# A change to a kernel

A Trainium2 kernel in raw Bass. Each change is traced through the code before it is run; then its result is given, and at the end why.

## The inputs

From the reference program:

~~~python
kernel_name = 'mk_adj_resnorm_d2_adj_r2_35a902'
_drawn_inputs = setup_inputs
def setup_inputs(seed: int=0):
    np.random.seed(seed)
    _w = jnp.asarray
    def _rec_inputs():
        import jax
        import jax.numpy as jnp
        _gk = jax.random.key(seed)
        x = 7.22e-05 + 1 * jax.random.normal(jax.random.fold_in(_gk, 1), (4096, 256), jnp.float32)
        _w = (1.0 + jnp.arange(4096, dtype=jnp.float32)) ** (-0.5)
        _w = _w / _w.mean()
        _pij = jnp.clip(0.00390625 * _w[:, None] * _w[None, :], 0.0, 1.0)
        _a = jax.random.uniform(jax.random.fold_in(_gk, 2), (4096, 4096)) < _pij
        _a = jnp.logical_or(_a, jnp.eye(4096, dtype=bool))
        _af = _a.astype(jnp.float32)
        _af = _af * jax.random.uniform(jax.random.fold_in(_gk, 3), (4096, 4096), jnp.float32, 0.05, 1)
        adj = _af
        return (x, adj)
    x, adj = _rec_inputs()
    def _L0_gnn_setup():
        import jax, jax.numpy as jnp
        import numpy as np
        N = 8192
        F_IN = 256
        F_OUT = 256
        key = jax.random.key(seed)
        k = jax.random.split(key, 6)
        h = jax.random.normal(k[0], (N, F_IN), dtype=jnp.float32)
        adj = jax.random.uniform(k[1], (N, N), dtype=jnp.float32)
        W_neigh = jax.random.normal(k[2], (F_OUT, F_IN), dtype=jnp.float32) * (1.0 / np.sqrt(F_IN))
        b_neigh = jax.random.normal(k[3], (F_OUT,), dtype=jnp.float32) * 0.01
        W_self = jax.random.normal(k[4], (F_OUT, F_IN), dtype=jnp.float32) * (1.0 / np.sqrt(F_IN))
        b_self = jax.random.normal(k[5], (F_OUT,), dtype=jnp.float32) * 0.01
        return {'h': h, 'adj': adj, 'W_neigh': W_neigh, 'b_neigh': b_neigh, 'W_self': W_self, 'b_self': b_self}
    _L0_gnn_all = _L0_gnn_setup()
    _L0_gnn_in = {k: v for k, v in _L0_gnn_all.items() if k in ('W_neigh', 'b_neigh', 'W_self', 'b_self')}
    del _L0_gnn_all
    def _L1_gnn_setup():
        import jax, jax.numpy as jnp
        import numpy as np
        N = 4096
        DIN = 256
        DOUT = 256
        key = jax.random.key(seed)
        k1, k2, k3 = jax.random.split(key, 3)
        x = jax.random.normal(k1, (N, DIN), dtype=jnp.float32)
        adj = jax.random.uniform(k2, (N, N), dtype=jnp.float32)
        W = jax.random.normal(k3, (DIN, DOUT), dtype=jnp.float32) * (1.0 / np.sqrt(DIN))
        b = jnp.zeros((DOUT,), dtype=jnp.float32)
        return {'x': x, 'adj': adj, 'W': W, 'b': b}
    _L1_gnn_all = _L1_gnn_setup()
    _L1_gnn_in = {k: v for k, v in _L1_gnn_all.items() if k in ('W', 'b')}
    del _L1_gnn_all
    return {'x': x, 'adj': adj, 'L0_gnn_W_neigh': _L0_gnn_in['W_neigh'], 'L0_gnn_b_neigh': _L0_gnn_in['b_neigh'], 'L0_gnn_W_self': _L0_gnn_in['W_self'], 'L0_gnn_b_self': _L0_gnn_in['b_self'], 'L1_gnn_W': _L1_gnn_in['W'], 'L1_gnn_b': _L1_gnn_in['b']}
def setup_inputs(seed=0):
    import zlib
    import numpy as np
    out = dict(_drawn_inputs(seed))
    spreads = {'L1_gnn_b': (0.0, 0.1)}
    factors = {'L0_gnn_b_neigh': 8.0, 'L0_gnn_b_self': 8.0}
    for name, (base, spread) in spreads.items():
        noise = np.random.default_rng([zlib.crc32(name.encode()), seed]).standard_normal(out[name].shape)
        drawn = base * np.exp(spread * noise) if base else spread * noise
        out[name] = jnp.asarray(drawn.astype(out[name].dtype))
    for name, factor in factors.items():
        out[name] = (out[name] * factor).astype(out[name].dtype)
    return out
~~~

## The kernel

This version passes the check below. Lines that stand in the diff are not repeated here, as marked.

~~~python
import numpy as np
import concourse.bass as bass
from concourse import mybir
from contextlib import ExitStack
N = 4096
F = 256
P = 128
FH = F // P
JT = N // P
IB = 512
NB = N // IB
TB = IB // P
UJ = 2
NU = JT // UJ
UW = UJ * IB
RING = 4
# ... lines 17 to 22 stand in the diff
def build(nc, x_nat, xt_in, adj_in, wn_in, bn_in, ws_in, bs_in, w1_in, b1_in, out):
    f32 = mybir.dt.float32
    f32r = mybir.dt.float32r
    ALU = mybir.AluOpType
    ACT = mybir.ActivationFunctionType
    ctx = ExitStack()
    with ctx:
        def sb(name, shape, dt=f32):
            return ctx.enter_context(nc.sbuf_tensor(name, shape, dt))
        def sem(name):
            return ctx.enter_context(nc.semaphore(name))
        x1_dram = nc.dram_tensor("x1_scratch", [NB, TB, P, F], f32, kind="Internal").ap()
        xs = sb("xs", [P, JT, 2, F], f32r)
        zs = sb("zs", [P, ZOWN, 2, F], f32r)
        raw = sb("raw", [P, RING, UW])
        hi = sb("hi", [P, RING, UW], f32r)
        lo = sb("lo", [P, RING, UW], f32r)
        acc = sb("acc", [P, 2, UW])
        st_hi = sb("st_hi", [P, FH, IB], f32r)
        st_lo = sb("st_lo", [P, FH, IB], f32r)
        xt = sb("xt_sb", [P, FH, IB])
        wn = sb("wn_sb", [P, 2, FH, F], f32r)
        ws = sb("ws_sb", [P, 2, FH, F], f32r)
        w1_hi, w1_lo = xs[:, TB], xs[:, TB + 1]
        res = sb("res", [P, TB, F])
        tt = sb("tt", [P, TB, F])
        bias0 = sb("bias0", [P, F])
        bias1 = sb("bias1", [P, F])
        bias_s = sb("bias_s", [P, F])
        ones = sb("ones", [P, 1])
        marks = sb("marks", [P, 3])
        root_in = sb("root_in", [P, 2 * TB])
        root = sb("root", [P, 2 * TB])
        inv_root = sb("inv_root", [P, 2 * TB])
        newton = sb("newton", [P, 2 * TB])
        rstd = inv_root[:, 0:TB]
        pos = sb("pos", [P, TB])
        rdeg = sb("rdeg", [P, TB])
        d_all = sb("d_all", [P, JT])
        d_cur = sb("d_cur", [P, TB])
        stats = sb("stats", [P, TB, 6])
        mv = sb("mv", [P, TB, 2])
        sums = sb("sums", [P, TB])
        nmean = sb("nmean", [P, TB])
        squares = sb("squares", [P, TB])
        nmr = sb("nmr", [P, TB])
# ... lines 69 to 75 stand in the diff
        tt_stored = sem("tt_stored")
        ones_set = sem("ones_set")
        xh_ready, xl_ready = sem("xh_ready"), sem("xl_ready")
        wh_ready, wl_ready = sem("wh_ready"), sem("wl_ready")
        xth_ready, xtl_ready = sem("xth_ready"), sem("xtl_ready")
        h_ready, l_ready, acc_done = sem("h_ready"), sem("l_ready"), sem("acc_done")
        acc_folded = sem("acc_folded")
        unit_done = sem("unit_done")
        sth_ready, stl_ready = sem("sth_ready"), sem("stl_ready")
        rs_summed, rs_copied = sem("rs_summed"), sem("rs_copied")
        tile_done, tile_read = sem("tile_done"), sem("tile_read")
        root_ready, root_taken = sem("root_ready"), sem("root_taken")
        mean_ready, squares_ready = sem("mean_ready"), sem("squares_ready")
        norm_ready = sem("norm_ready")
        x1_ready, zh_ready, z_ready = sem("x1_ready"), sem("zh_ready"), sem("z_ready")
        half_done, y_ready = sem("half_done"), sem("y_ready")
        dve_chain = sem("dve_chain")
        block = ctx.enter_context(nc.Block())
        def slot(u):
            return u % RING
        def is_last(e):
            return isinstance(e, int) and e == NB - 1
# ... lines 98 to 104 stand in the diff
            return (res, tt)[c % 2][:, :, :]
        def z_tile(t, e):
            if is_last(e):
                return xs[:, t:t + 1]
            return zs[:, bass.ds(e * TB + t, 1)]
        def moving_weight(layer, part, k):
            if layer == 0:
                return wn[:, part, k, :]
            return (w1_lo if part else w1_hi)[:, k, :]
        def stationary(layer, part, jt, f):
            if layer == 0:
                return xs[:, jt, part, f * P:(f + 1) * P]
            src = zs[:, jt] if jt < ZOWN else xs[:, jt - ZOWN]
            return src[:, part, f * P:(f + 1) * P]
        def layers(eng, one_block, last_epilogue):
            for layer in range(2):
                one_block(layer, 0, 0, None if layer == 0 else (0, NB - 1))
                with eng.Fori(1, NB - 1, 2) as b:
                    one_block(layer, b, 1, (layer, b - 1))
                    one_block(layer, b + 1, 0, (layer, b))
                one_block(layer, NB - 1, 1, (layer, NB - 2))
            last_epilogue((1, NB - 1))
        @block.sync
# ... lines 128 to 146 stand in the diff
                sp.dma_start(xt[:, :, :], xt_in[b]).then_inc(xt_full, 16)
            def load_residual(layer, e):
                if layer == 1:
                    sp.wait_ge(tt_stored, (NB + 1) * 16)
                rows = x_nat[e] if layer == 0 else x1_dram[e].rearrange("t p f -> p t f")
                sp.dma_start(res[:, :, :], rows).then_inc(res_full, 16)
            def one_block(layer, b, parity, epi):
# ... lines 154 to 160 stand in the diff
                        else:
                            sp.wait_ge(l_ready, g0 + (u - RING + 1))
                        if layer == 0 or (is_first(b) and u < RING):
                            sp.wait_ge(acc_done, g0 + (u - RING + 1))
                    sp.dma_start(raw[:, slot(u), :], adj_in[b, u]).then_inc(raw_full[slot(u)], 16)
# ... lines 166 to 186 stand in the diff
        def _(pool):
            pool.memset(ones[:, :], 1.0).then_inc(ones_set, 1)
            pool.memset(marks[:, 0:1], 0.0).then_inc(tt_stored, 16)
        @block.scalar
        def _(act):
            def split_hi(dst, src):
                return act.activation(dst, src, ACT.Copy)
            def prologue(b, v):
                if v == xt_unit(b):
                    act.wait_ge(xt_full, (b + 1) * 16)
                    if not is_first(b):
                        act.wait_ge(tile_done, b * TB)
                    split_hi(st_hi[:, :, :], xt[:, :, :]).then_inc(xth_ready, 1)
            def before_unit(n, parity, v):
                if v == 3:
                    act.wait_ge(unit_done, (n + 1) * NU)
                    split_hi(st_hi[:, :, :], ps_main[parity][:, :, :]).then_inc(sth_ready, 1)
            def square_tiles(n, pair):
                act.wait_ge(mean_ready, n * 2 + (pair + 1))
                for t in (2 * pair, 2 * pair + 1):
                    act.activation(ps_epi[:, t, 0:F], tt[:, t, :], ACT.Square, bias=nmean[:, t:t + 1],
                                   accum_out=squares[:, t:t + 1]).then_inc(squares_ready, 1)
            def norm_tile(n, t):
                if t == 0:
                    act.wait_ge(norm_ready, n + 1)
                act.activation(tt[:, t, :], tt[:, t, :], ACT.Identity, bias=nmr[:, t:t + 1],
                               scale=rstd[:, t:t + 1]).then_inc(x1_ready, 1)
            def z_hi(n, e, t):
                act.wait_ge(x1_ready, n * TB + (t + 1))
                act.activation(z_tile(t, e)[:, 0, 0, :], tt[:, t, :], ACT.Copy,
                               scale=d_cur[:, t:t + 1]).then_inc(zh_ready, 1)
            def after_unit(layer, e, v):
                n = e + layer * NB
                if v in (8, 10):
                    square_tiles(n, v // 2 - 4)
                if v == 11:
                    act.wait_ge(root_ready, n + 1)
                    m = 2 * TB if layer == 0 else TB
                    act.activation(root[:, 0:m], root_in[:, 0:m], ACT.Sqrt).then_inc(root_taken, 1)
                if v == 13:
                    norm_tile(n, 0)
                    norm_tile(n, 1)
                    if layer == 0:
                        z_hi(n, e, 0)
                if v == 14:
                    norm_tile(n, 2)
                    norm_tile(n, 3)
                    if layer == 0:
                        z_hi(n, e, 1)
                if v == 15:
                    if layer == 0:
                        z_hi(n, e, 2)
                        z_hi(n, e, 3)
                    act.wait_ge(x1_ready, (n + 1) * TB)
                    dst = (x1_dram if layer == 0 else out)[e]
                    act.dma_start(dst.rearrange("t p f -> p t f"), tt[:, :, :]).then_inc(tt_stored, 16)
            def one_block(layer, b, parity, epi):
                g0 = b * NU + layer * NB * NU
# ... lines 245 to 259 stand in the diff
                            split_hi(ws[:, 0], xt[:, :, F:2 * F]).then_inc(wh_ready, 1)
                    else:
                        before_unit(epi[1] + epi[0] * NB, 1 - parity, u)
                        if layer == 1 and is_first(b) and u == 6:
                            act.wait_ge(w1_full, 16)
                            split_hi(w1_hi, xt[:, :, 0:F]).then_inc(wh_ready, 1)
                    if layer == 0:
                        prologue(b, u)
                    if epi is None and u < WHOLE:
                        continue
                    act.wait_ge(raw_full[slot(u)], (k0 + (u // RING + 1)) * 16)
                    if not (epi is None and u < RING):
                        act.wait_ge(unit_done, g0 + (u - RING + 1))
                    split_hi(hi[:, slot(u), :], raw[:, slot(u), :]).then_inc(h_ready, 1)
# ... lines 274 to 291 stand in the diff
        LINKS = (2 + 2 * TB + 4, 1 + TB + 4)
        @block.vector
        def _(dve):
            links = [0, 0]
            def link(ins):
                links[0] += 1
                return ins.then_inc(dve_chain, 1)
            def linked(but=0):
                dve.wait_ge(dve_chain, links[1] + links[0] - but)
            def split_lo(dst, src, hi_part):
                return dve.tensor_tensor(dst, src, hi_part.bitcast(f32), ALU.subtract)
            def prologue(b, v, p):
                if (v, p) == (xt_unit(b), 1):
                    dve.wait_ge(xth_ready, b + 1)
                    split_lo(st_lo[:, :, :], xt[:, :, :], st_hi[:, :, :]).then_inc(xtl_ready, 1)
            def begin(layer, e):
                links[0], links[1] = 0, e * LINKS[layer] + (NB * LINKS[0] if layer else 0)
            def degrees(e, p):
                sums_of_rows = ps_epi[:, TB - 1, 0:TB]
                if p == 0:
                    dve.wait_ge(rs_summed, e + 1)
                    link(dve.tensor_scalar(rdeg[:, :], sums_of_rows, EPS_DEG, None, ALU.add))
                if p == 1:
                    dve.tensor_scalar(pos[:, :], sums_of_rows, 0.0, None, ALU.is_gt)
                    linked()
                    link(dve.reciprocal(rdeg[:, :], rdeg[:, :]))
                if p == 2:
                    dve.tensor_scalar(root_in[:, TB:2 * TB], sums_of_rows, TINY, None, ALU.max)\
                       .then_inc(rs_copied, 1)
            def scale_product(layer, n, t):
                dve.wait_ge(tile_done, n * TB + (t + 1))
                if t == 0:
                    dve.wait_ge(tt_stored, (n + 1) * 16)
                    linked()
                ins = dve.scalar_tensor_tensor(
                    out=tt[:, t, :], in0=ps_epi[:, t, 0:F], scalar=(rdeg, d_cur)[layer][:, t:t + 1],
                    in1=(bias0, bias1)[layer][:, :], op0=ALU.mult, op1=ALU.add)
                if layer == 0:
                    link(ins)
                else:
                    ins.then_inc(tile_read, 1)
            def add_self(n, t):
                linked()
                dve.tensor_tensor(tt[:, t, :], ps_epi[:, t, F:2 * F], tt[:, t, :], ALU.add)\
                   .then_inc(tile_read, 1)
            def add_residual(n, t):
                if t == 0:
                    dve.wait_ge(res_full, (n + 1) * 16)
                dve.wait_ge(tile_read, n * TB + (t + 1))
                link(dve.scalar_tensor_tensor(out=tt[:, t, :], in0=tt[:, t, :], scalar=0.0, in1=res[:, t, :],
                                              op0=ALU.max, op1=ALU.add, accum_out=sums[:, t:t + 1]))
            def negate_means(pair):
                linked()
                at = slice(2 * pair, 2 * pair + 2)
                dve.tensor_scalar(nmean[:, at], sums[:, at], -1.0 / F, None, ALU.mult).then_inc(mean_ready, 1)
            def root_argument(n):
                dve.wait_ge(squares_ready, (n + 1) * TB)
                dve.tensor_scalar(root_in[:, 0:TB], squares[:, :], 1.0 / F, EPS_NORM, ALU.mult, ALU.add)\
                   .then_inc(root_ready, 1)
            def newton_step(layer, n, step):
                m = 2 * TB if layer == 0 else TB
                r, q, a = inv_root[:, 0:m], newton[:, 0:m], root_in[:, 0:m]
                if step == 0:
                    dve.wait_ge(root_taken, n + 1)
                    link(dve.reciprocal(r, root[:, 0:m]))
                if step == 1:
                    linked()
                    link(dve.scalar_tensor_tensor(out=q, in0=a, scalar=-0.5, in1=r, op0=ALU.mult, op1=ALU.mult))
                if step == 2:
                    linked()
                    link(dve.tensor_tensor(q, q, r, ALU.mult))
                if step == 3:
                    linked()
                    link(dve.scalar_tensor_tensor(out=r, in0=q, scalar=1.5, in1=r, op0=ALU.add, op1=ALU.mult))
            def norm_scales(layer, e):
                linked()
                if layer == 0:
                    r_sum = inv_root[:, TB:2 * TB]
                    dve.tensor_tensor(d_cur[:, :], r_sum, pos[:, :], ALU.mult)
                    dve.tensor_tensor(d_all[:, bass.ds(e * TB, TB)], r_sum, pos[:, :], ALU.mult)
                dve.tensor_tensor(nmr[:, :], nmean[:, :], rstd, ALU.mult).then_inc(norm_ready, 1)
            def z_lo(n, e, t):
                dve.wait_ge(zh_ready, n * TB + (t + 1))
                z = z_tile(t, e)
                dve.scalar_tensor_tensor(out=z[:, 0, 1, :], in0=tt[:, t, :], scalar=d_cur[:, t:t + 1],
                                         in1=z[:, 0, 0, :].bitcast(f32), op0=ALU.mult,
                                         op1=ALU.subtract).then_inc(z_ready, 1)
            def epilogue(layer, e, parity, v, p):
                n = e + layer * NB
                if (v, p) == (0, 0):
                    begin(layer, e)
                if (v, p) == (0, 1) and layer == 0:
                    dve.wait_ge(acc_done, (e + 1) * NU)
                    a = acc[:, parity, :]
                    dve.tensor_tensor(a[:, 0:IB], a[:, 0:IB], a[:, IB:UW], ALU.add).then_inc(acc_folded, 1)
                if (v, p) == (3, 0):
                    dve.wait_ge(sth_ready, n + 1)
                    split_lo(st_lo[:, :, :], ps_main[parity][:, :, :], st_hi[:, :, :]).then_inc(stl_ready, 1)
                if v == 4 and layer == 0:
                    degrees(e, p)
                if (v, p) == (4, 0) and layer == 1:
                    link(dve.tensor_copy(d_cur[:, :], d_all[:, bass.ds(e * TB, TB)]))
                if 5 <= v < 5 + TB:
                    if p == 0:
                        scale_product(layer, n, v - 5)
                    if p == 1 and layer == 0:
                        add_self(n, v - 5)
                    if p == 2:
                        add_residual(n, v - 5)
                if v in (7, 9) and p == 1:
                    negate_means((v - 7) // 2)
                if (v, p) == (11, 0):
                    root_argument(n)
                if (v, p) == (11, 2):
                    newton_step(layer, n, 0)
                if v == 12:
                    newton_step(layer, n, p + 1)
                if (v, p) == (13, 0):
                    norm_scales(layer, e)
                if v == 15 and layer == 0:
                    z_lo(n, e, p)
                    if p == 2:
                        z_lo(n, e, 3)
            def one_block(layer, b, parity, epi):
                g0 = b * NU + layer * NB * NU
                def place(u, p):
                    if epi is not None:
                        epilogue(*epi, 1 - parity, u, p)
                    if layer == 0:
# ... lines 421 to 432 stand in the diff
                        if u == 15:
                            dve.wait_ge(bias_full, 48)
                            dve.tensor_tensor(bias0[:, :], bias0[:, :], bias_s[:, :], ALU.add)
                    elif layer == 1 and is_first(b) and u == 6:
                        dve.wait_ge(wh_ready, 3)
# ... lines 438 to 443 stand in the diff
                        split_lo(lo[:, slot(u), :], raw[:, slot(u), :], hi[:, slot(u), :]).then_inc(l_ready, 1)
                    place(u, 1)
                    if layer == 0:
                        a = acc[:, parity, :]
                        if u == 1:
                            dve.tensor_tensor(a, raw[:, slot(0), :], raw[:, slot(1), :], ALU.add)\
                               .then_inc(acc_done, 2)
                        if u > 1:
                            dve.wait_ge(acc_done, g0 + u)
                            dve.tensor_tensor(a, a, raw[:, slot(u), :], ALU.add).then_inc(acc_done, 1)
                    place(u, 2)
                assert epi is None or links[0] == LINKS[epi[0]], links
            def last_epilogue(epi):
                layer, e = epi
# ... lines 458 to 489 stand in the diff
        def _(pe):
            def product(ps, rows, weight):
                passes = [(st_hi, 0), (st_hi, 1), (st_lo, 0)]
                for k in range(FH):
                    for q, (st, part) in enumerate(passes):
                        last = pe.matmul(ps, st[:, k, rows], weight(part, k),
                                         start=(k == 0 and q == 0), stop=(k == FH - 1 and q == 2))
                return last
            def prologue(b, u):
                t = u - xt_unit(b)
                if 0 <= t < TB:
                    if t == 0:
                        pe.wait_ge(wl_ready, 2)
                        pe.wait_ge(xtl_ready, b + 1)
                    product(ps_epi[:, t, F:2 * F], slice(t * P, (t + 1) * P), lambda part, k: ws[:, part, k, :])
            def epilogue(layer, e, parity, u):
                n = e + layer * NB
                if u == 0 and layer == 0:
                    pe.wait_ge(acc_folded, e + 1)
                    pe.wait_ge(ones_set, 1)
                    for t in range(TB):
                        last = pe.matmul(ps_epi[:, TB - 1, t:t + 1], acc[:, parity, t * P:(t + 1) * P],
                                         ones[:, :], start=True, stop=True)
                    last.then_inc(rs_summed, 1)
                if 1 <= u < 1 + TB:
                    t = u - 1
                    if t == 0:
                        pe.wait_ge(stl_ready, n + 1)
                    if t == TB - 1 and layer == 0:
                        pe.wait_ge(rs_copied, e + 1)
                    product(ps_epi[:, t, 0:F], slice(t * P, (t + 1) * P),
                            lambda part, k: moving_weight(layer, part, k)).then_inc(tile_done, 1)
# ... lines 522 to 571 stand in the diff
    from concourse.bass_utils import run_bass_kernel_spmd
    as_np = np.asarray
    x, adj = as_np(x), as_np(adj)
    def contraction_rows(w):
        return np.ascontiguousarray(w.reshape(FH, P, F).transpose(1, 0, 2))
    arrays = {
        "x_nat": np.ascontiguousarray(x.reshape(NB, TB, P, F).transpose(0, 2, 1, 3)),
        "xt": np.ascontiguousarray(x.T.reshape(FH, P, NB, IB).transpose(2, 1, 0, 3)),
        "adj_t": np.ascontiguousarray(adj.T.reshape(NU, UJ, P, NB, IB).transpose(3, 0, 2, 1, 4))
                   .reshape(NB, NU, P, UW),
        "wn": contraction_rows(as_np(L0_gnn_W_neigh).T),
        "bn": as_np(L0_gnn_b_neigh),
        "ws": contraction_rows(as_np(L0_gnn_W_self).T),
        "bs": as_np(L0_gnn_b_self),
        "w1": contraction_rows(as_np(L1_gnn_W)),
        "b1": as_np(L1_gnn_b),
    }
    nc = bacc.Bacc("TRN2", target_bir_lowering=False, num_devices=1)
    args = [nc.dram_tensor(name, a.shape, mybir.dt.from_np(a.dtype), kind="ExternalInput").ap()
            for name, a in arrays.items()]
    out = nc.dram_tensor("out", (NB, TB, P, F), mybir.dt.float32, kind="ExternalOutput").ap()
    build(nc, *args, out)
    r = run_bass_kernel_spmd(nc, [arrays], core_ids=[0])
    return r.results[0]["out"].reshape(N, F)
~~~

## The check

Each version is built for the chip and then run in the instruction-level simulator with its race detector on. The run must end, and the outputs must be finite and agree with the reference within bounds. A version can fail by a data race, a semaphore race, a deadlock, NaN or inf, wrong values, a read of memory that it has not written, or a refusal by the build. The simulator fills memory that was never written with NaN and refuses most reads of bytes that still belong to an earlier tile. The race detector takes semaphore waits and drains, with what follows from them, as order. Queue order serves between TensorE's matmuls and transposes, except in the row-tile case below; on another engine it does not order a compute instruction's write after an earlier compute instruction's read, whatever the distance. It also counts as data races, when nothing orders them, two engines on one PSUM bank and 32-partition quadrant, reads included; two matmuls from different row tiles of one tiling mode into one bank and quadrant; and two Pool instructions in which different Q7 cores both read or both write the same 16 partitions, the cores being counted from each operand's start partition. A wait on an engine's compute instruction covers its earlier compute instructions. Most reads of SBUF or PSUM bytes last written under another tensor's name are refused, padding included.

## Change 1, to the kernel above

~~~diff
--- before.py
+++ after.py
@@ -17,6 +17,10 @@
 XC = 4
 WHOLE = XC // UJ
 ZOWN = JT - TB
+HB = IB // 2
+HT = TB // 2
+TAIL = NU - RING
+WARM = 7
 EPS_DEG = 1e-5
 EPS_NORM = 1e-5
 TINY = 1e-35
@@ -69,7 +73,9 @@
         ps_main = [ctx.enter_context(nc.psum_tensor(f"ps_main{i}", [P, FH, IB], f32)) for i in range(2)]
         ps_epi = ctx.enter_context(nc.psum_tensor("ps_epi", [P, TB, 2 * F], f32))
         raw_full = [sem(f"raw_full{s}") for s in range(RING)]
-        x_first_full = [sem(f"x_first_full{u}") for u in range(WHOLE)]
+        raw_head = sem("raw_head")
+        x_first_full = [sem(f"x_first_full{i}") for i in range(3)]
+        warm_set = sem("warm_set")
         x_full = [sem(f"x_full{s}") for s in range(2)]
         wn_full, ws_full, w1_full, bias_full = sem("wn_full"), sem("ws_full"), sem("w1_full"), sem("bias_full")
         xt_full, res_full = sem("xt_full"), sem("res_full")
@@ -98,7 +104,7 @@
         def is_first(b):
             return isinstance(b, int) and b == 0
         def xt_unit(b):
-            return 10 if is_first(b) else 9
+            return 11 if is_first(b) else 9
         def x_stage(c):
             if c == 0:
                 return acc[:, 1, :].rearrange("p (t f) -> p t f", t=XC)
@@ -128,19 +134,17 @@
         def _(sp):
             def load_x(c):
                 if c >= 3:
-                    sp.wait_ge(xl_ready, c - 1)
+                    sp.wait_ge(xl_ready, c - 2)
                 sp.dma_start(x_stage(c), x_nat[c]).then_inc(x_full[c % 2], 16)
-            def load_x_first(half):
-                at = slice(half * UJ, (half + 1) * UJ)
-                sp.dma_start(x_stage(0)[:, at, :], x_nat[0, :, at, :]).then_inc(x_first_full[half], 16)
             def load_weights():
                 sp.dma_start(xt[:, :, 0:F], wn_in).then_inc(wn_full, 16)
                 sp.dma_start(xt[:, :, F:2 * F], ws_in).then_inc(ws_full, 16)
+            def load_biases():
                 for dst, src in ((bias0, bn_in), (bias_s, bs_in), (bias1, b1_in)):
                     sp.dma_start(dst[:, :], src.rearrange("(a n) -> a n", a=1).to_broadcast([P, F]))\
                       .then_inc(bias_full, 16)
             def load_xt(b, u):
-                if u != (8 if is_first(b) else 3):
+                if u != (11 if is_first(b) else 3):
                     return
                 if is_first(b):
                     sp.wait_ge(wl_ready, 2)
@@ -154,7 +158,9 @@
                 g0 = b * NU + layer * NB * NU
                 for u in range(NU):
                     if epi is None and u == 0:
-                        load_x_first(0)
+                        sp.dma_start(raw[:, 0, 0:IB], adj_in[0, 0, :, 0:IB]).then_inc(raw_head, 16)
+                        sp.dma_start(raw[:, 0, IB:UW], adj_in[0, 0, :, IB:UW]).then_inc(raw_full[0], 16)
+                        continue
                     if not (epi is None and u < RING):
                         if epi is None and u - RING < WHOLE:
                             sp.wait_ge(unit_done, u - RING + 1)
@@ -166,21 +172,23 @@
                     if layer == 0:
                         load_xt(b, u)
                     if epi is None:
-                        if u == 0:
-                            load_x_first(1)
-                        elif u % 2 == 1 and u < NU - 1:
+                        if u % 2 == 1 and u < NU - 1:
                             load_x((u + 1) // 2)
-                        if u == 4:
+                        if u == 8:
                             load_weights()
+                        if u == 12:
+                            load_biases()
                     elif u == 2:
                         load_residual(*epi)
                         if layer == 1 and is_first(b):
                             sp.dma_start(xt[:, :, 0:F], w1_in).then_inc(w1_full, 16)
             def last_epilogue(epi):
                 load_residual(*epi)
-                for t in range(TB // 2):
-                    sp.wait_ge(y_ready, t + 1)
+                for t in range(HT):
+                    sp.wait_ge(x1_ready, (2 * NB - 1) * TB + t + 1)
                     sp.dma_start(out[NB - 1, t], tt[:, t, :]).then_inc(tt_stored, 16)
+                sp.wait_ge(y_ready, 1)
+                sp.dma_start(out[NB - 1, HT], tt[:, HT, :]).then_inc(tt_stored, 16)
                 sp.wait_ge(tt_stored, (2 * NB + TB) * 16)
             layers(sp, one_block, last_epilogue)
         @block.gpsimd
@@ -245,15 +253,15 @@
                 k0 = b * (NU // RING) + layer * NB * (NU // RING)
                 for u in range(NU):
                     if epi is None:
-                        if u % 2 == 0:
+                        if u % 2 == 0 and u > 0:
                             c = u // 2
-                            if c == 0:
-                                for full in x_first_full:
-                                    act.wait_ge(full, 16)
-                            else:
-                                act.wait_ge(x_full[c % 2], 16 * ((c + 1) // 2))
+                            act.wait_ge(x_full[c % 2], 16 * ((c + 1) // 2))
                             split_hi(xs[:, c * XC:(c + 1) * XC, 0, :], x_stage(c)).then_inc(xh_ready, 1)
-                        if u == 7:
+                        if u == NU - 1:
+                            for full in x_first_full:
+                                act.wait_ge(full, 16)
+                            split_hi(xs[:, 0:XC, 0, :], x_stage(0)).then_inc(xh_ready, 1)
+                        if u == 8:
                             act.wait_ge(wn_full, 16)
                             split_hi(wn[:, 0], xt[:, :, 0:F]).then_inc(wh_ready, 1)
                             act.wait_ge(ws_full, 16)
@@ -274,18 +282,31 @@
                     if epi is not None:
                         after_unit(*epi, u)
             def last_epilogue(epi):
-                for f in range(FH):
-                    act.wait_ge(half_done, f + 1)
-                    split_hi(st_hi[:, f, :], ps_main[1][:, f, :]).then_inc(sth_ready, 1)
-                act.wait_ge(root_ready, 2 * NB)
-                act.activation(root[:, 0:TB], root_in[:, 0:TB], ACT.Sqrt).then_inc(root_taken, 1)
-                act.wait_ge(norm_ready, 2 * NB)
-                for t in range(TB // 2, TB):
+                def stationary_hi(h, f):
+                    act.wait_ge(half_done, h * FH + f + 1)
+                    at = slice(h * HB, (h + 1) * HB)
+                    split_hi(st_hi[:, f, at], ps_main[1][:, f, at]).then_inc(sth_ready, 1)
+                def square_root(h):
+                    act.wait_ge(root_ready, 2 * NB + h)
+                    at = slice(h * HT, (h + 1) * HT)
+                    act.activation(root[:, at], root_in[:, at], ACT.Sqrt).then_inc(root_taken, 1)
+                def normalise(h, t):
+                    act.wait_ge(norm_ready, 2 * NB + h)
                     act.activation(tt[:, t, :], tt[:, t, :], ACT.Identity, bias=nmr[:, t:t + 1],
                                    scale=rstd[:, t:t + 1]).then_inc(x1_ready, 1)
-                for i, t in enumerate(range(TB // 2, TB)):
-                    act.wait_ge(x1_ready, (2 * NB - 1) * TB + i + 1)
-                    act.dma_start(out[NB - 1, t], tt[:, t, :]).then_inc(tt_stored, 16)
+                stationary_hi(0, 0)
+                stationary_hi(0, 1)
+                square_root(0)
+                stationary_hi(1, 0)
+                stationary_hi(1, 1)
+                normalise(0, 0)
+                normalise(0, 1)
+                square_root(1)
+                normalise(1, TB - 1)
+                act.wait_ge(x1_ready, (2 * NB - 1) * TB + HT + 1)
+                act.dma_start(out[NB - 1, TB - 1], tt[:, TB - 1, :]).then_inc(tt_stored, 16)
+            for i, at in enumerate((slice(0, 1), slice(1, 2), slice(2, XC))):
+                act.dma_start(x_stage(0)[:, at, :], x_nat[0, :, at, :]).then_inc(x_first_full[i], 16)
             act.wait_ge(ones_set, 1)
             act.activation(marks[:, 1:2], ones[:, :], ACT.Copy).then_inc(h_ready, WHOLE)
             layers(act, one_block, last_epilogue)
@@ -421,12 +442,15 @@
                         prologue(b, u, p)
                 for u in range(NU):
                     if epi is None:
-                        if u % 2 == 0:
+                        if u % 2 == 0 and u > 0:
                             c = u // 2
                             at = slice(c * XC, (c + 1) * XC)
-                            dve.wait_ge(xh_ready, c + 1)
+                            dve.wait_ge(xh_ready, c)
                             split_lo(xs[:, at, 1, :], x_stage(c), xs[:, at, 0, :]).then_inc(xl_ready, 1)
-                        if u == 7:
+                        if u == NU - 1:
+                            dve.wait_ge(xh_ready, JT // XC)
+                            split_lo(xs[:, 0:XC, 1, :], x_stage(0), xs[:, 0:XC, 0, :]).then_inc(xl_ready, 1)
+                        if u == 8:
                             for i, (w, cols) in enumerate(((wn, slice(0, F)), (ws, slice(F, 2 * F)))):
                                 dve.wait_ge(wh_ready, i + 1)
                                 split_lo(w[:, 1], xt[:, :, cols], w[:, 0]).then_inc(wl_ready, 1)
@@ -438,6 +462,8 @@
                         split_lo(w1_lo, xt[:, :, 0:F], w1_hi).then_inc(wl_ready, 1)
                     place(u, 0)
                     if epi is None and u < WHOLE:
+                        if u == 0:
+                            dve.wait_ge(raw_head, 16)
                         dve.wait_ge(raw_full[slot(u)], 16)
                     else:
                         dve.wait_ge(h_ready, g0 + (u + 1))
@@ -458,32 +484,53 @@
                 n = e + layer * NB
                 begin(layer, e)
                 link(dve.tensor_copy(d_cur[:, :], d_all[:, e * TB:(e + 1) * TB]))
-                for f in range(FH):
-                    dve.wait_ge(sth_ready, n + 1 + f)
-                    split_lo(st_lo[:, f, :], ps_main[1][:, f, :], st_hi[:, f, :]).then_inc(stl_ready, 1)
-                for t in range(TB + 2):
-                    if t < TB:
-                        scale_product(layer, n, t)
-                    if 1 <= t <= TB:
-                        add_residual(n, t - 1)
-                    if t >= 2:
-                        linked(but=1)
-                        link(dve.bn_stats(stats[:, t - 2, :], tt[:, t - 2, :]))
-                linked()
-                for t in range(TB):
-                    last = dve.bn_aggr(mv[:, t, :], stats[:, t, :])
-                link(last)
-                linked()
-                dve.tensor_scalar(root_in[:, 0:TB], mv[:, :, 1], EPS_NORM, None, ALU.add).then_inc(root_ready, 1)
-                for step in range(4):
-                    newton_step(layer, n, step)
-                linked()
-                dve.scalar_tensor_tensor(out=nmr[:, :], in0=mv[:, :, 0], scalar=-1.0, in1=rstd,
-                                         op0=ALU.mult, op1=ALU.mult).then_inc(norm_ready, 1)
-                dve.wait_ge(norm_ready, 2 * NB)
-                for t in range(TB // 2):
-                    dve.tensor_scalar(tt[:, t, :], tt[:, t, :], rstd[:, t:t + 1], nmr[:, t:t + 1],
-                                      ALU.mult, ALU.add).then_inc(y_ready, 1)
+                def stationary_lo(h, f):
+                    dve.wait_ge(sth_ready, n + 1 + h * FH + f)
+                    at = slice(h * HB, (h + 1) * HB)
+                    split_lo(st_lo[:, f, at], ps_main[1][:, f, at], st_hi[:, f, at]).then_inc(stl_ready, 1)
+                def statistics(t):
+                    linked(but=1 if t % HT == 0 else 0)
+                    link(dve.bn_stats(stats[:, t, :], tt[:, t, :]))
+                def rows(h):
+                    t = h * HT
+                    scale_product(layer, n, t)
+                    scale_product(layer, n, t + 1)
+                    add_residual(n, t)
+                    add_residual(n, t + 1)
+                    statistics(t)
+                    statistics(t + 1)
+                    linked()
+                    dve.bn_aggr(mv[:, t, :], stats[:, t, :])
+                    link(dve.bn_aggr(mv[:, t + 1, :], stats[:, t + 1, :]))
+                    linked()
+                    at = slice(t, t + HT)
+                    dve.tensor_scalar(root_in[:, at], mv[:, at, 1], EPS_NORM, None, ALU.add).then_inc(root_ready, 1)
+                def scales(h):
+                    at = slice(h * HT, (h + 1) * HT)
+                    r, q, a = inv_root[:, at], newton[:, at], root_in[:, at]
+                    dve.wait_ge(root_taken, 2 * NB + h)
+                    link(dve.reciprocal(r, root[:, at]))
+                    linked()
+                    link(dve.scalar_tensor_tensor(out=q, in0=a, scalar=-0.5, in1=r, op0=ALU.mult, op1=ALU.mult))
+                    linked()
+                    link(dve.tensor_tensor(q, q, r, ALU.mult))
+                    linked()
+                    link(dve.scalar_tensor_tensor(out=r, in0=q, scalar=1.5, in1=r, op0=ALU.add, op1=ALU.mult))
+                    linked()
+                    dve.scalar_tensor_tensor(out=nmr[:, at], in0=mv[:, at, 0], scalar=-1.0, in1=r,
+                                             op0=ALU.mult, op1=ALU.mult).then_inc(norm_ready, 1)
+                stationary_lo(0, 0)
+                stationary_lo(0, 1)
+                rows(0)
+                stationary_lo(1, 0)
+                scales(0)
+                stationary_lo(1, 1)
+                rows(1)
+                scales(1)
+                dve.wait_ge(norm_ready, 2 * NB + 1)
+                dve.tensor_scalar(tt[:, HT, :], tt[:, HT, :], rstd[:, HT:HT + 1], nmr[:, HT:HT + 1],
+                                  ALU.mult, ALU.add).then_inc(y_ready, 1)
+            dve.memset(xs[:, JT - 1, :, :].bitcast(f32), 0.0).then_inc(warm_set, 1)
             dve.memset(marks[:, 2:3], 0.0).then_inc(l_ready, WHOLE)
             layers(dve, one_block, last_epilogue)
         @block.tensor
@@ -522,50 +569,85 @@
             def one_block(layer, b, parity, epi):
                 g0 = b * NU + layer * NB * NU
                 ps = ps_main[parity]
-                for u in range(NU):
+                ends = layer == 1 and is_last(b)
+                if epi is None:
+                    pe.wait_ge(warm_set, 1)
+                    for _ in range(WARM):
+                        pe.matmul(ps_main[1][:, 0, :], xs[:, JT - 1, 0, 0:P], xs[:, JT - 1, :, :].rearrange("p a f -> p (a f)"),
+                                  start=True, stop=True)
+                elif layer == 0:
+                    pe.wait_ge(xl_ready, JT // XC)
+                for u in range(TAIL if ends else NU):
                     if epi is None and u < WHOLE:
-                        pe.wait_ge(x_first_full[u], 16)
-                        pe.wait_ge(raw_full[slot(u)], 16)
-                        for f, q in [(f, q) for f in range(FH) for q in range(UJ)]:
+                        for q, f in [(q, f) for q in range(UJ) for f in range(FH)]:
+                            if f == 0:
+                                if u == 0:
+                                    pe.wait_ge(x_first_full[q], 16)
+                                    pe.wait_ge(raw_full[0] if q else raw_head, 16)
+                                elif q == 0:
+                                    pe.wait_ge(x_first_full[2], 16)
+                                    pe.wait_ge(raw_full[slot(u)], 16)
                             jt = u * UJ + q
                             last = pe.matmul(ps[:, f, :], x_stage(0)[:, jt, f * P:(f + 1) * P],
                                              raw[:, slot(u), q * IB:(q + 1) * IB], start=(jt == 0), stop=False)
                         last.then_inc(unit_done, 1)
                         continue
                     if epi is None and u % 2 == 0:
-                        pe.wait_ge(xl_ready, u // 2 + 1)
+                        pe.wait_ge(xl_ready, u // 2)
                     if layer == 1 and epi[0] == 0:
                         pe.wait_ge(z_ready, UJ * (u + 1))
                     if layer == 1 and epi[0] == 1 and u == 0:
                         pe.wait_ge(wl_ready, 3)
                     pe.wait_ge(l_ready, g0 + (u + 1))
-                    ends = layer == 1 and is_last(b) and u == NU - 1
                     for f, q in [(f, q) for f in range(FH) for q in range(UJ)]:
                         jt = u * UJ + q
                         cols = slice(q * IB, (q + 1) * IB)
                         for i, (part, mov) in enumerate(((0, hi), (0, lo), (1, hi))):
                             last = pe.matmul(ps[:, f, :], stationary(layer, part, jt, f), mov[:, slot(u), cols],
                                              start=(jt == 0 and i == 0), stop=(jt == JT - 1 and i == 2))
-                        if ends and q == UJ - 1:
-                            last.then_inc(half_done, 1)
-                    if not ends:
-                        last.then_inc(unit_done, 1)
+                    last.then_inc(unit_done, 1)
                     if epi is not None:
                         epilogue(*epi, 1 - parity, u)
                     if layer == 0:
                         prologue(b, u)
             def last_epilogue(epi):
                 n = 2 * NB - 1
-                passes = [(st_hi, 0), (st_hi, 1), (st_lo, 0)]
-                for k in range(FH):
-                    pe.wait_ge(stl_ready, n + 1 + k)
-                    for t in range(TB):
-                        for q, (st, part) in enumerate(passes):
+                g0 = n * NU
+                ps = ps_main[1]
+                def half_unit(h, f, u):
+                    if (h, f) == (0, 0):
+                        pe.wait_ge(z_ready, UJ * (u + 1))
+                        pe.wait_ge(l_ready, g0 + (u + 1))
+                    for q in range(UJ):
+                        jt = u * UJ + q
+                        cols = slice(q * IB + h * HB, q * IB + (h + 1) * HB)
+                        for i, (part, mov) in enumerate(((0, hi), (0, lo), (1, hi))):
+                            last = pe.matmul(ps[:, f, h * HB:(h + 1) * HB], stationary(1, part, jt, f),
+                                             mov[:, slot(u), cols], start=False, stop=(jt == JT - 1 and i == 2))
+                    if u == NU - 1:
+                        last.then_inc(half_done, 1)
+                def half_product(h, k):
+                    pe.wait_ge(stl_ready, n + 1 + h * FH + k)
+                    for t in range(h * HT, (h + 1) * HT):
+                        for q, (st, part) in enumerate(((st_hi, 0), (st_hi, 1), (st_lo, 0))):
                             last = pe.matmul(ps_epi[:, t, 0:F], st[:, k, t * P:(t + 1) * P],
                                              moving_weight(1, part, k),
                                              start=(k == 0 and q == 0), stop=(k == FH - 1 and q == 2))
                         if k == FH - 1:
                             last.then_inc(tile_done, 1)
+                for f in range(FH):
+                    for u in range(TAIL, NU):
+                        half_unit(0, f, u)
+                half_unit(1, 0, TAIL)
+                half_unit(1, 0, TAIL + 1)
+                half_product(0, 0)
+                half_product(0, 1)
+                half_unit(1, 0, TAIL + 2)
+                half_unit(1, 0, TAIL + 3)
+                for u in range(TAIL, NU):
+                    half_unit(1, 1, u)
+                half_product(1, 0)
+                half_product(1, 1)
             layers(pe, one_block, last_epilogue)
 def kernel(x, adj, L0_gnn_W_neigh, L0_gnn_b_neigh, L0_gnn_W_self, L0_gnn_b_self, L1_gnn_W, L1_gnn_b):
     import concourse.bacc as bacc
~~~

### Trace

1. The hunks, in order.
- Constants: HB = 256, HT = 2, TAIL = 16 − 4 = 12, WARM = 7.
- Semaphores: new `raw_head`, `warm_set`; `x_first_full` has three members.
- `xt_unit(0)` goes from 10 to 11.
- SP: `load_x` waits `xl_ready >= c - 2`; `load_x_first` is removed; biases split off; the first `xt` load moves to u = 11.
- SP: raw slot 0 loads in two halves; weights at u = 8, biases at u = 12.
- SP tail: stores of `tt` tiles 0 and 1 on `x1_ready`, tile 2 on `y_ready`.
- ACT block 0: chunk 0 is split at u = 15, weights at u = 8.
- ACT tail works in halves on `ps_main[1]`, `st_hi`, `root`, `tt`; ACT issues the three `x_stage(0)` loads.
- DVE block 0: same reordering, plus a `raw_head` wait.
- DVE tail in halves; a memset of `xs[:, 31]` through an f32 bitcast.
- PE: warm-up matmuls into `ps_main[1][:, 0, :]`; the last block stops at u = 11; `half_unit` and `half_product` finish it.

2. Banks. `ps_main[1]` is `[P, 2, 512]` f32. One f row is 512 × 4 = 2048 bytes. The Trainium skill, page "PSUM — Partial Sum Buffer", gives a bank as 2 KiB and says that two engines on one bank and quadrant collide even at disjoint columns. With the tensor starting on a bank edge, f is one bank, and h = 0 (columns 0–255) and h = 1 (columns 256–511) share it. All accesses span 128 partitions.

3. Chunk counts in block 0. ACT splits c = 1..7 at u = 2..14, so `xh_ready` = c after chunk c, and chunk 0 at u = 15 makes 8. DVE waits `xh_ready >= c`, then `JT // XC` = 8. `xl_ready` = c after chunk c. `load_x(3)` reuses the stage of chunk 1 and waits 1; `load_x(7)` waits 5. PE at u = 2 needs tiles 4–7 and waits `u // 2` = 1; at u = 14 it waits 7. Block 1 waits 8 before it reads `xs[:, 0:4]`. The counts agree.

4. Can `x_stage(0)`, which is `acc[:, 1]`, be overwritten before the late split? DVE overwrites it in block 1 at u = 1. ACT's read is covered by `dve.wait_ge(xh_ready, JT // XC)`. DVE's own read increments `xl_ready` to 8, PE waits for 8 at the start of block 1, and DVE at block 1, u = 1 waits `h_ready >= 18`. ACT gives that after `unit_done >= 14`, which still belongs to block 0, so that chain does not carry the order. At u = 0 the epilogue waits `acc_done >= 16`, reached by the add at u = 15, which follows the split on DVE. A wait on a compute instruction covers the engine's earlier compute instructions, and this orders it.

5. Warm-up. PE reads `xs[:, 31]` after `warm_set`. ACT rewrites it at u = 14, after its u = 13 wait on `unit_done >= 10`, which follows the warm-up matmuls on PE. Output 512 f32 fits one bank; block 1 restarts that bank with `start=True`. The memset writes an f32r tensor as f32 and feeds an f32r matmul; the Trainium skill does not say whether the build accepts that.

6. Weights and `xt`. SP issues `load_weights` at u = 8 after `l_ready >= 5`; ACT waits `wn_full` at u = 8; no cycle. SP at u = 11 issues the raw load, then waits `wl_ready >= 2` (DVE u = 8). ACT at u = 11 waits `xt_full`; the `tile_done` wait is skipped for b = 0. DVE splits at (11, 1); PE products run at u = 11..14. SP reaches u = 12 without depending on them. `load_x(7)` at u = 13 needs `xl_ready >= 5`, given at u = 10. Biases issued at u = 12 are waited for at u = 15 with 48. No deadlock here.

7. Last block, n = 15, g0 = 240. ACT at u = 15 waits `unit_done >= 240 + 12` = 252; PE gives 240 + 12 after u = 11. The PE epilogue of block 14 lies in u = 1..4, inside the shortened loop. `z_ready >= 32` was reached in the first block of layer 1. Slots 0–3 hold units 12–15, so nothing overwrites `hi` or `lo`.

8. PE tail order: half (0,0) into bank f = 0 gives `half_done` = 1; half (0,1) into bank f = 1 gives 2; then `half_unit(1, 0, 12)` and `half_unit(1, 0, 13)` write `ps[:, 0, 256:512]`, bank f = 0 again. The waits in `half_unit` sit under `if (h, f) == (0, 0)`, so these two units wait on nothing.

9. Who reads bank f = 0 then? ACT `stationary_hi(0, 0)` waits `half_done >= 1` and reads `ps_main[1][:, 0, 0:256]`, raising `sth_ready` to 16. DVE `stationary_lo(0, 0)` waits 16 and reads the same region, raising `stl_ready` to 16. Is PE's write in step 8 ordered after either read? PE's first wait on `stl_ready` is in `half_product(0, 0)`, which comes after `half_unit(1, 0, TAIL + 1)`. No printed PE wait before it derives from `sth_ready` = 16: the `l_ready` waits refer to splits that precede ACT's tail. Are the reads ordered after the writes instead? ACT's read waits only for 1, and ACT enters its tail without any later PE increment. So PE's write and ACT's read of one bank and quadrant have no order in either direction. The time spent on half (0,1) is distance, not order. This is a bank conflict by the rule of the check, on every schedule, and DVE's read repeats it.

10. Remaining tail places. Bank f = 1: `half_unit(1, 1, u)` follows `half_product(0, 1)`, which waits `stl_ready >= 17`, covering both readers. `half_unit(1, 0, 14)` follows the wait for 16. Accumulation: `start=False` continues on bits set by the full-width units. `ps_epi` tile t is 512 f32, its own bank. `root_ready`, `root_taken` and `norm_ready` stand at 15, so waits 16 and 17 match h = 0, 1. `x1_ready` stands at 60: tiles 0, 1, 3 give 61, 62, 63, as waited. `tt_stored`: 16 + 15 × 16 + 4 × 16 = 320 = (16 + 4) × 16.

11. Deadlock in the tail? DVE `rows(0)` needs `tile_done` 61, 62 from `half_product(0, 1)`; ACT `square_root(0)` needs `rows(0)`; `stationary_hi(1, ·)` needs `half_done` 3 and 4, which PE gives without further waits; `scales(0)` needs `square_root(0)`. Every chain resolves.

12. Weighing. The certain fault is the unordered PE write in `half_unit(1, 0, TAIL)` against ACT's and DVE's reads of the same bank of `ps_main[1]`. It comes late in the run, so a refusal of the bitcast memset (step 5) would precede it, but the printed lines do not establish one. The forecast is a data race on a PSUM bank.

Verdict before the run: it fails with a data race (chance of passing: 6 in 100).

### Result

The version failed with a data race.

~~~text
PsumBankConflict: PSUM bank conflict (core 0): PE WRITE(ps_main1) and the earlier Activation READ(ps_main1) both use PSUM bank 2, partitions 0-31, and nothing orders them: the earlier instruction is Activation instruction #475 and engine PE is only synchronized with Activation instructions through #473.
Prior Instruction I-1757 : ACT Activation wait:S[half_done]>=1 out=[dt.float32r@st_hi_set:[[1024, 128], [1, 256]]] in=[dt.float32@ps_main1_set:[[1024, 128], [1, 256]], 0, 1, 0] func=ActivationFunctionType.Copy  update:S[sth_ready]++1
Current Instruction I-5189 :  PE Matmult out=[dt.float32@ps_main1_set+256:[[1024, 128], [1, 256]]] in=[dt.float32r@hi_set+256:[[4096, 128], [1, 256]], dt.float32r@zs_set+12288:[[14336, 128], [1, 128]]] start_tensor_calc=False stop_tensor_calc=False tile_size=(128, 128) tile_position=(0, 0) 
~~~

## Trying a fix

Step 9 found this fault. The message's prior instruction, Activation #475 on `half_done>=1`, is `stationary_hi(0, 0)`; the Matmult at `ps_main1_set+256` is `half_unit(1, 0, TAIL)`. PE reaches only #473. The wait in `half_product(0, 0)` must precede that write, covering both readers.

~~~diff
--- before.py
+++ after.py
@@ -639,7 +639,7 @@
                     for u in range(TAIL, NU):
                         half_unit(0, f, u)
+                half_product(0, 0)
                 half_unit(1, 0, TAIL)
                 half_unit(1, 0, TAIL + 1)
-                half_product(0, 0)
                 half_product(0, 1)
                 half_unit(1, 0, TAIL + 2)
~~~

PE now waits `stl_ready >= 16` before it returns to bank f = 0; DVE's split behind that count waited for ACT's `sth_ready`, so both reads are ordered. Bank f = 1 is already guarded by 17. No count changes, and the wait needs only `half_done` 1, given earlier, so no cycle arises. Accumulation in `ps_epi` continues across the moved units, in other banks. The remaining risk is a tail fault hidden behind the first stop. Chance of passing: 88 in 100.

The patched version stopped with an error in the simulator.

~~~text
RuntimeError: I-5196: start=False matmul into ps_main1 outside an open accumulation group in that PSUM bank (none started, already stopped, or the data belongs to another group): missing start=True?
~~~

### A second try, on top of the first

The race report is gone, and a second fault that it hid now shows. I-5196 is likely the first matmul of `half_unit(1, 0, TAIL)`, seven numbers after I-5189, since six matmuls moved ahead. Units 0 to 11 open one group per bank f with 512 columns. `half_unit(0, 0, 15)` passes `stop=True` at jt = 31, which closes the group of that whole bank; columns 256 to 511 of the same bank then continue with `start=False`. A restart would lose units 0 to 11. Withholding the stop would leave ACT reading an open group. So each column half gets its own bank in the last block, with both f inside one group. Readers wait for both f, and DVE waits for both ACT reads of the bank.

~~~diff
--- before.py
+++ after.py
@@ -284,7 +284,7 @@
             def last_epilogue(epi):
                 def stationary_hi(h, f):
-                    act.wait_ge(half_done, h * FH + f + 1)
+                    act.wait_ge(half_done, (h + 1) * FH)
                     at = slice(h * HB, (h + 1) * HB)
-                    split_hi(st_hi[:, f, at], ps_main[1][:, f, at]).then_inc(sth_ready, 1)
+                    split_hi(st_hi[:, f, at], ps_main[1][:, h, f * HB:(f + 1) * HB]).then_inc(sth_ready, 1)
                 def square_root(h):
                     act.wait_ge(root_ready, 2 * NB + h)
@@ -486,7 +486,8 @@
                 link(dve.tensor_copy(d_cur[:, :], d_all[:, e * TB:(e + 1) * TB]))
                 def stationary_lo(h, f):
-                    dve.wait_ge(sth_ready, n + 1 + h * FH + f)
+                    dve.wait_ge(sth_ready, n + (h + 1) * FH)
                     at = slice(h * HB, (h + 1) * HB)
-                    split_lo(st_lo[:, f, at], ps_main[1][:, f, at], st_hi[:, f, at]).then_inc(stl_ready, 1)
+                    split_lo(st_lo[:, f, at], ps_main[1][:, h, f * HB:(f + 1) * HB],
+                             st_hi[:, f, at]).then_inc(stl_ready, 1)
                 def statistics(t):
                     linked(but=1 if t % HT == 0 else 0)
@@ -567,4 +568,13 @@
                     product(ps_epi[:, t, 0:F], slice(t * P, (t + 1) * P),
                             lambda part, k: moving_weight(layer, part, k)).then_inc(tile_done, 1)
+            def half_passes(h, f, u):
+                for q in range(UJ):
+                    jt = u * UJ + q
+                    cols = slice(q * IB + h * HB, q * IB + (h + 1) * HB)
+                    for i, (part, mov) in enumerate(((0, hi), (0, lo), (1, hi))):
+                        last = pe.matmul(ps_main[1][:, h, f * HB:(f + 1) * HB], stationary(1, part, jt, f),
+                                         mov[:, slot(u), cols], start=(f == 0 and jt == 0 and i == 0),
+                                         stop=(f == FH - 1 and jt == JT - 1 and i == 2))
+                return last
             def one_block(layer, b, parity, epi):
                 g0 = b * NU + layer * NB * NU
@@ -600,5 +610,7 @@
                         pe.wait_ge(wl_ready, 3)
                     pe.wait_ge(l_ready, g0 + (u + 1))
-                    for f, q in [(f, q) for f in range(FH) for q in range(UJ)]:
+                    for h, f in [(h, f) for h in range(IB // HB) for f in range(FH) if ends]:
+                        last = half_passes(h, f, u)
+                    for f, q in [(f, q) for f in range(FH) for q in range(UJ) if not ends]:
                         jt = u * UJ + q
                         cols = slice(q * IB, (q + 1) * IB)
@@ -614,15 +626,9 @@
                 n = 2 * NB - 1
                 g0 = n * NU
-                ps = ps_main[1]
                 def half_unit(h, f, u):
                     if (h, f) == (0, 0):
                         pe.wait_ge(z_ready, UJ * (u + 1))
                         pe.wait_ge(l_ready, g0 + (u + 1))
-                    for q in range(UJ):
-                        jt = u * UJ + q
-                        cols = slice(q * IB + h * HB, q * IB + (h + 1) * HB)
-                        for i, (part, mov) in enumerate(((0, hi), (0, lo), (1, hi))):
-                            last = pe.matmul(ps[:, f, h * HB:(h + 1) * HB], stationary(1, part, jt, f),
-                                             mov[:, slot(u), cols], start=False, stop=(jt == JT - 1 and i == 2))
+                    last = half_passes(h, f, u)
                     if u == NU - 1:
                         last.then_inc(half_done, 1)
@@ -639,7 +645,7 @@
                     for u in range(TAIL, NU):
                         half_unit(0, f, u)
-                half_product(0, 0)
                 half_unit(1, 0, TAIL)
                 half_unit(1, 0, TAIL + 1)
+                half_product(0, 0)
                 half_product(0, 1)
                 half_unit(1, 0, TAIL + 2)
~~~

Each bank now has one start and one stop, and is read only after the stop. PE's second half uses the other bank, so the original order of its tail returns without the race. The waits become `half_done` 2 and 4, `sth_ready` 17 and 19; PE reaches 4 without needing ACT's second half, so no cycle arises. The main risk is f = 1 beginning with `start=False` on cleared bits, which the group check could refuse. Chance of passing: 77 in 100.

The patched version passed the check.

The pass bears out the bank-per-half layout, including f = 1 beginning with `start=False`; the patched version was not run on a chip. It cures both faults. The first try's reordering was taken back and stays unproven. It gives up evacuating f = 0 of a half while PE computes f = 1. In "seven numbers after I-5189, since six matmuls moved ahead", the six account for six only; the seventh fits the `stl_ready` wait of `half_product(0, 0)`, which moved ahead with them.

## Why change 1 failed

The rule that decides the first fault: two engines must not use one PSUM bank and quadrant without a wait between them. The check states it. Before the change, PE wrote a bank no more after its `half_done`, so ACT and DVE read a finished bank.

The runs showed a second rule, enforced by the simulator on this kernel's matmuls, which all span 128 partitions: a matmul with `start=False` needs an open accumulation group in its bank, and a stop closes the group for the whole bank, columns it did not write included. Before the change, each f had one group, in a bank of its own, and its stop came with the last matmul. The Trainium skill, page "PSUM — Partial Sum Buffer", gives the stop flag no observable effect on trn2 silicon, so this second refusal alone does not show wrong sums there.

On a chip, an overlap in time raises `PSUM_COLLISION` and mostly corrupts the read; whether these overlap is not run.

The trace in hindsight. Step 9 decided the first fault, building on steps 2 and 8. Step 2 assumed that `ps_main[1]` starts on a bank edge; the message's one bank for both halves agrees. The doubt in step 5 is settled for the build and the simulator: the bitcast memset was accepted and stays in the patched version. Step 10 followed the written-bits, but not the group that the first half's stop closes, and so missed the second fault. The conflict with DVE's read, which step 9 also named, is absent from the patched version, where PE's second half writes another bank.

To carry over. When a tail is split by columns so that evacuation of one half overlaps matmuls on the other, compute which bank each half falls in. If both share a 2 KiB bank and a quadrant, check that waits order PE's writes to the second half against every read of the first, one way or the other, and that the first half's stop does not close a group which the second still continues.
